# Cross-attention block with gated feed-forward layer over sixteen batches

A Trainium2 kernel in raw Bass, and a series of changes to it. Each change is traced through the code, then its result is given.

The kernel sends sixteen batches through layer norm, cross-attention, an output projection with residual, a second norm and a gated feed-forward layer. Every engine runs turns -3 to 18, the middle nine in a hardware loop, and a turn's eight steps work on several batches at different stages. Large weights and activations are split into high and low parts. Scores are computed once for their maximum and again with that shift carried by two extra rows of `qs` against rows of ones in `ks`. TensorE jobs share four PSUM banks in the order of `JOBS`, batch buffers rotate over three slots, and counting semaphores order the engines and the DMAs.

## The inputs

The reference program's inputs, by name, type and shape:

~~~text
x: float32 [16, 256, 256]
ctx_1024: float32 [16, 120, 256]
L0_xattn_Wq: float32 [256, 256]
L0_xattn_bq: float32 [256]
L0_xattn_Wk: float32 [256, 256]
L0_xattn_bk: float32 [256]
L0_xattn_Wv: float32 [256, 256]
L0_xattn_bv: float32 [256]
L0_xattn_Wo: float32 [256, 256]
L0_xattn_bo: float32 [256]
L0_xattn_temperature: float32 [16, 1, 1]
L0_ffn_w_gate: int32 [768, 256]
L0_ffn_w_up: int32 [768, 256]
L0_ffn_w_down: int32 [256, 768]
~~~

## The kernel

This version passes the check below.

~~~python
import concourse.bass as bass
from concourse import mybir
from contextlib import ExitStack
F32 = mybir.dt.float32
F32R = mybir.dt.float32r
BF16 = mybir.dt.bfloat16
I32 = mybir.dt.int32
ALU = mybir.AluOpType
ACT = mybir.ActivationFunctionType
AX = mybir.AxisListType
P = 128
RING = 3
FIRST, LAST = -3, 18
LOOP_FROM, LOOP_TURNS = 4, 3
JOBS = [
    (0, "k", 0, 2, 0), (0, "gateup", 3, -3, 1), (0, "normT1", 0, 2, 2),
    (1, "wo", 0, -2, 0), (1, "gateup", 4, -3, 1),
    (2, "shift", 0, 0, 2), (2, "gateup", 5, -3, 0),
    (3, "q", 0, 2, 1), (3, "v", 0, 2, 2),
    (4, "down", 0, -3, 3), (4, "normT2", 0, -2, 0),
    (5, "down", 1, -3, 1), (5, "gateup", 0, -2, 2),
    (6, "attQ", 0, -1, 3), (6, "attQ", 1, -1, 0), (6, "gateup", 1, -2, 1),
    (7, "gateup", 2, -2, 2), (7, "attT", 0, -1, 3),
]
STEPS = 8
class Batch:
    def __init__(self, loop, c):
        self.loop, self.c = loop, c
    def __add__(self, d):
        return Batch(self.loop, self.c + d)
    @property
    def slot(self):
        return self.c % RING
    def exists(self, n_batches):
        return self.loop is not None or 0 <= self.c < n_batches
    def count(self, per, k):
        c = self.c * per + k
        assert self.loop is None or c > 0, (self.c, per, k)
        return c if self.loop is None else self.loop * (RING * per) + c
    def slot_count(self, per, k):
        c = (self.c // RING) * per + k
        assert self.loop is None or c > 0, (self.c, per, k)
        return c if self.loop is None else self.loop * per + c
    def number(self):
        return self.c if self.loop is None else self.loop * RING + self.c
def at_least(eng, sem, value):
    if not (isinstance(value, int) and value <= 0):
        eng.wait_ge(sem, value)
def turns(eng, turn):
    for c in range(FIRST, LOOP_FROM):
        turn(Batch(None, c))
    with eng.Fori(0, LOOP_TURNS) as j:
        for u in range(RING):
            turn(Batch(j, LOOP_FROM + u))
    for c in range(LOOP_FROM + RING * LOOP_TURNS, LAST + 1):
        turn(Batch(None, c))
def build(nc, x, ctx, wqT, bq, wkT, bk, wvT, bv, woT, bo, temp, tempc, wgT, wuT, wdT, out):
    NB, NQ, C = x.shape
    NKV = ctx.shape[2]
    H = temp.shape[0]
    D = C // H
    HID = wgT.shape[1]
    CC = C // P
    QT = NQ // P
    HC = H // CC
    FC = HID // P
    VW = 2 * D
    HQ = 4
    SCALE = float(D) ** -0.5
    EPS = 1e-5
    DEQ = 1.0 / 127.0
    HG = 2
    AG = H * QT // STEPS
    Q_PARTS = (0, 1, 0, 2, 0, 1)
    K_PARTS = (0, 0, 1, 0, 2, 1)
    KS_ROWS = len(Q_PARTS) * D
    assert CC == 2 and QT == 2 and H * 16 == C and FC == 6 and NB == 16
    assert H == HG * STEPS and AG * NKV <= 512
    es = ExitStack()
    with es:
        def sb(name, shape, dt=F32):
            return es.enter_context(nc.sbuf_tensor(name, shape, dt))
        def psum(name, shape):
            return es.enter_context(nc.psum_tensor(name, shape, F32))
        def sem(name):
            return es.enter_context(nc.semaphore(name))
        wq = sb("wq", [P, 2, CC, C], F32R)
        wk = sb("wk", [P, 2, CC, C], F32R)
        wv = sb("wv", [P, 2, CC, C], F32R)
        wo = sb("wo", [P, 2, CC, C], F32R)
        wg = sb("wg", [P, 2, CC, HID], F32R)
        wu = sb("wu", [P, 2, CC, HID], F32R)
        wd = sb("wd", [P, 2, FC, C], F32R)
        temp_row = sb("temp_row", [P, H])
        temp_col = sb("temp_col", [P, CC])
        bq_col = sb("bq_col", [P, CC])
        bk_col = sb("bk_col", [P, CC])
        bv_row = sb("bv_row", [P, C])
        bo_row = sb("bo_row", [P, C])
        ident = sb("ident", [P, P])
        wide_max = sb("wide_max", [P, 3])
        wide_any = sb("wide_any", [P, 1])
        ones_col = sb("ones_col", [P, 1])
        wide_int = sb("wide_int", [1, 1], I32)
        minus_half = sb("minus_half", [P, QT])
        eps_col = sb("eps_col", [P, QT])
        x_tok = sb("x_tok", [P, RING, QT, C])
        x_res = sb("x_res", [P, RING, QT, C])
        ctx_raw = sb("ctx_raw", [P, RING, CC, NKV])
        ctxT = sb("ctxT", [P, 2, CC, NKV], F32R)
        stats = sb("stats", [P, 2, QT, 6])
        meanvar = sb("meanvar", [P, 2, QT, 2])
        vareps = sb("vareps", [P, 2, QT])
        rstd = sb("rstd", [P, 2, QT])
        xn1 = sb("xn1", [P, QT, C])
        xn2 = sb("xn2", [P, QT, C])
        xn1T = sb("xn1T", [P, 2, CC, NQ], F32R)
        xn2T = sb("xn2T", [P, 2, CC, NQ], F32R)
        q3 = sb("q3", [P, 3, CC, NQ], BF16)
        k3 = sb("k3", [P, 3, CC, NKV], BF16)
        q_rest = sb("q_rest", [P, CC, NQ])
        k_rest = sb("k_rest", [P, CC, NKV])
        qs = [sb(f"qs{r}", [KS_ROWS + 2, H, NQ], BF16) for r in range(RING)]
        ks = [sb(f"ks{r}", [KS_ROWS + 2, H, NKV], BF16) for r in range(RING)]
        v_one = [sb(f"v_one{r}", [NKV, H, VW]) for r in range(RING)]
        negmax = sb("negmax", [P, RING, QT, H])
        shiftT = sb("shiftT", [H, 2, NQ], BF16)
        probs = sb("probs", [P, 4, HG * NQ])
        pv_T = sb("pv_T", [P, H // HQ, NQ])
        rsum = sb("rsum", [P, QT, H])
        att = sb("att", [P, QT, C])
        attT = sb("attT", [P, 2, CC, NQ], F32R)
        x1 = sb("x1", [P, RING, QT, C])
        tanh_g = sb("tanh_g", [P, 2, NQ])
        hid = sb("hid", [P, 2, NQ])
        hidT = sb("hidT", [P, 2, FC, NQ], F32R)
        y = sb("y", [P, RING, QT, C])
        raw_w = probs[:].rearrange("p a (b c) -> p a b c", c=C)
        raw_i = y[:].bitcast(I32).rearrange("p r t c -> p (r t c)")
        raw_f = x1[:].rearrange("p r t c -> p (r t c)")
        ps_a = psum("ps_a", [P, 512])
        ps_b = psum("ps_b", [P, 512])
        ps_o = psum("ps_o", [P, H // HQ, NQ])
        ps_w = [psum(f"ps_w{b}", [P, 512]) for b in range(4)]
        weight_in = {k: sem(f"w{k}_in") for k in "kqvo"}
        temp_in, bias_in = sem("temp_in"), sem("bias_in")
        gate_in, up_in, down_in = sem("gate_in"), sem("up_in"), sem("down_in")
        x_in = [sem(f"x_in{r}") for r in range(RING)]
        xres_in = [sem(f"xres_in{r}") for r in range(RING)]
        ctx_in = [sem(f"ctx_in{r}") for r in range(RING)]
        qs_in = [sem(f"qs_in{r}") for r in range(RING)]
        ks_in = [sem(f"ks_in{r}") for r in range(RING)]
        shift_in = [sem(f"shift_in{r}") for r in range(RING)]
        stored = [sem(f"stored{r}") for r in range(RING)]
        consts_done = sem("consts_done")
        ident_done = sem("ident_done")
        temp_step = sem("temp_step")
        w_ready = {k: sem(f"w{k}_ready") for k in "kqvo"}
        wide_got, wide_col, wide_sum, wide_set = sem("wide_got"), sem("wide_col"), sem("wide_sum"), sem("wide_set")
        gint_f, gint_hi, gint_lo = sem("gint_f"), sem("gint_hi"), sem("gint_lo")
        full = {k: sem(f"{k}_full") for k in ("shift", "normT2", "down", "gateup", "normT1", "q", "attQ", "attT", "k", "v", "wo")}
        a_full, b_full, pv_done = sem("a_full"), sem("b_full"), sem("pv_done")
        hi = {k: sem(f"{k}_hi") for k in ("shift", "normT2", "normT1", "q", "attT", "k", "ctx", "hid")}
        mid = {k: sem(f"{k}_mid") for k in ("q", "k")}
        pv_copied = sem("pv_copied")
        exp_done, tanh_done = sem("exp_done"), sem("tanh_done")
        emptied = {k: sem(f"{k}_emptied") for k in ("shift", "normT2", "down", "gateup", "normT1", "q", "attQ", "attT", "k", "v", "wo")}
        a_max, rsum_done = sem("a_max"), sem("rsum_done")
        stats1, stats2 = sem("stats1"), sem("stats2")
        var1, var2 = sem("var1"), sem("var2")
        xn1_done, xn2_done = sem("xn1_done"), sem("xn2_done")
        gated_done = sem("gated_done")
        eps1, eps2 = sem("eps1"), sem("eps2")
        rstd1, rstd2 = sem("rstd1"), sem("rstd2")
        ctx_lo, hid_lo, xres_done = sem("ctx_lo"), sem("hid_lo"), sem("xres_done")
        lowest = {k: sem(f"{k}_lowest") for k in ("q", "k")}
        per_batch = {"gateup": FC, "down": QT, "attQ": QT}
        PV = H // HQ
        def job_count(kind, idx, n):
            return n.count(per_batch.get(kind, 1), idx + 1)
        def job_before(pos, i):
            bank, back = JOBS[pos][4], 0
            while True:
                pos -= 1
                if pos < 0:
                    pos, back = pos + len(JOBS), back + 1
                if (i + -back).c < FIRST - 1:
                    return None
                _, kind, idx, off, its_bank = JOBS[pos]
                n = i + (off - back)
                if its_bank == bank and n.exists(NB):
                    return kind, idx, n
        def bank_of(kind, idx):
            return next(ps_w[bank] for _, k, x_, _, bank in JOBS if (k, x_) == (kind, idx))
        def hidden_chunk(i, g):
            return (i + -2, g - 5) if g >= 5 else (i + -3, g + 3) if g <= 2 else (None, 0)
        def first_pass(i, g):
            return (i + 1, g - 2) if g >= 2 else (i, g + 6)
        def second_pass(i, g):
            return (i, g - 4) if g >= 4 else (i + -1, g + 4)
        block = es.enter_context(nc.Block())
        @block.sync
        def _(sp):
            def row(v):
                return v.rearrange("(a n) -> a n", a=1)
            def load_weight(k, w):
                sp.dma_start(raw_w[:, "kqvo".index(k)], w.rearrange("(c p) n -> p c n", p=P)).then_inc(weight_in[k], 16)
            def load_x_and_ctx(n):
                at_least(sp, ctx_lo, (n + -RING).count(1, 1))
                sp.dma_start(ctx_raw[:, n.slot], ctx[n.number()].rearrange("(c p) k -> p c k", p=P)).then_inc(ctx_in[n.slot], 16)
                at_least(sp, xn1_done, (n + -RING).count(1, 1))
                sp.dma_start(x_tok[:, n.slot], x[n.number()].rearrange("(t p) c -> p t c", p=P)).then_inc(x_in[n.slot], 16)
            load_weight("k", wkT)
            load_x_and_ctx(Batch(None, 0))
            sp.dma_start(temp_row[:], temp.rearrange("h a b -> (a b) h").to_broadcast([P, H])).then_inc(temp_in, 16)
            sp.dma_start(temp_col[:], tempc).then_inc(temp_in, 16)
            sp.dma_start(bq_col[:], bq).then_inc(temp_in, 16)
            load_weight("q", wqT)
            sp.dma_start(bk_col[:], bk).then_inc(bias_in, 16)
            sp.dma_start(bv_row[:], row(bv).to_broadcast([P, C])).then_inc(bias_in, 16)
            sp.dma_start(bo_row[:], row(bo).to_broadcast([P, C])).then_inc(bias_in, 16)
            load_weight("v", wvT)
            load_weight("o", woT)
            def stack(kind, n, t, dst, arrived, parts):
                if kind == "k":
                    at_least(sp, b_full, (n + -RING).count(STEPS, STEPS))
                for part, ready in enumerate((hi, mid, lowest)):
                    sp.wait_ge(ready[kind], n.count(1, 1))
                    for r in range(len(parts)):
                        if parts[r] == part:
                            sp.dma_start(dst[n.slot][r * D:(r + 1) * D], t[:, part]).then_inc(arrived[n.slot], 16)
            def turn(i):
                if i.exists(NB):
                    sp.wait_ge(emptied["shift"], i.count(1, 1))
                    for part in range(2):
                        sp.dma_start(qs[i.slot][KS_ROWS + part:KS_ROWS + part + 1], shiftT[:, part]).then_inc(shift_in[i.slot], 16)
                n = i + 3
                if n.exists(NB) and (n.loop is not None or n.c > 0):
                    load_x_and_ctx(n)
                if (i + 2).exists(NB):
                    stack("k", i + 2, k3, ks, ks_in, K_PARTS)
                if i.exists(NB):
                    at_least(sp, emptied["wo"], (i + -RING).count(1, 1))
                    sp.dma_start(x_res[:, i.slot], x[i.number()].rearrange("(t p) c -> p t c", p=P)).then_inc(xres_in[i.slot], 16)
                if (i + 2).exists(NB):
                    stack("q", i + 2, q3, qs, qs_in, Q_PARTS)
                n = i + -3
                if n.exists(NB):
                    sp.wait_ge(emptied["down"], n.count(QT, QT))
                    sp.dma_start(out[n.number()].rearrange("(t p) c -> p t c", p=P), y[:, n.slot]).then_inc(stored[n.slot], 16)
            for r in range(RING):
                sp.sem_inc(stored[r], 16)
            turns(sp, turn)
            for r in range(RING):
                sp.wait_ge(stored[r], 16 * (1 + len(range(r, NB, RING))))
        @block.gpsimd
        def _(pool):
            nc.gpsimd.memset(ident[:], 0.0).then_inc(ident_done, 1)
            pool.wait_ge(ident_done, 1)
            nc.gpsimd.affine_select(out=ident[:], in_=ident[:], compare_op=ALU.not_equal, fill=1.0, base=0,
                                    pattern=[[-1, P]], channel_multiplier=1).then_inc(ident_done, 1)
            nc.gpsimd.memset(minus_half[:], -0.5)
            nc.gpsimd.memset(eps_col[:], EPS)
            nc.gpsimd.memset(ones_col[:], 1.0)
            for r in range(RING):
                nc.gpsimd.memset(v_one[r][:], 1.0)
                last = nc.gpsimd.memset(ks[r][:], 1.0)
            last.then_inc(consts_done, 1)
            pool.wait_ge(consts_done, 1)
            def integer_weight_lo(k, w):
                pool.wait_ge(gint_hi, k + 1)
                flat = w[:, 1].rearrange("p c n -> p (c n)")
                nc.gpsimd.tensor_tensor(flat, raw_f, w[:, 0].bitcast(F32).rearrange("p c n -> p (c n)"),
                                        ALU.subtract).then_inc(gint_lo, 1)
            def rsqrt(which, n, got, eps_sem, out_sem):
                pool.wait_ge(got, n.count(1, 1))
                nc.gpsimd.tensor_tensor(vareps[:, which], meanvar[:, which, :, 1], eps_col[:], ALU.add).then_inc(eps_sem, 1)
                pool.wait_ge(eps_sem, n.count(1, 1))
                nc.gpsimd.tensor_tensor(rstd[:, which], vareps[:, which], minus_half[:], ALU.pow).then_inc(out_sem, 1)
            def hidden_lo(n, f):
                pool.wait_ge(hi["hid"], n.count(FC, f + 1))
                nc.gpsimd.tensor_tensor(hidT[:, 1, f], hid[:, f % 2], hidT[:, 0, f].bitcast(F32), ALU.subtract).then_inc(hid_lo, 1)
            def third(kind, n, t, rest):
                pool.wait_ge(mid[kind], n.count(1, 1))
                nc.gpsimd.tensor_tensor(t[:, 2], rest[:], t[:, 1], ALU.subtract).then_inc(lowest[kind], 1)
            def turn(i):
                early, late, ahead = i + -3, i + -2, i + 2
                if early.exists(NB):
                    hidden_lo(early, 2)
                if ahead.exists(NB):
                    third("k", ahead, k3, k_rest)
                if early.exists(NB):
                    hidden_lo(early, 3)
                    hidden_lo(early, 4)
                if late.exists(NB):
                    rsqrt(1, late, var2, eps2, rstd2)
                if early.exists(NB):
                    hidden_lo(early, 5)
                if ahead.exists(NB):
                    third("q", ahead, q3, q_rest)
                n = i + 3
                if n.exists(NB):
                    pool.wait_ge(hi["ctx"], n.count(1, 1))
                    nc.gpsimd.tensor_tensor(ctxT[:, 1], ctx_raw[:, n.slot], ctxT[:, 0].bitcast(F32), ALU.subtract).then_inc(ctx_lo, 1)
                if i.exists(NB):
                    pool.wait_ge(xres_in[i.slot], i.slot_count(1, 1) * 16)
                    if i.c == 0:
                        pool.wait_ge(bias_in, 16 * 3)
                    for t in range(QT):
                        last = nc.gpsimd.tensor_tensor(x_res[:, i.slot, t], x_res[:, i.slot, t], bo_row[:], ALU.add)
                    last.then_inc(xres_done, 1)
                if n.exists(NB):
                    rsqrt(0, n, var1, eps1, rstd1)
                if late.exists(NB):
                    hidden_lo(late, 0)
                if late.exists(NB):
                    hidden_lo(late, 1)
                if i.loop is None and -2 <= i.c <= 0:
                    integer_weight_lo(i.c + 2, (wg, wu, wd)[i.c + 2])
            turns(pool, turn)
        @block.scalar
        def _(act):
            def integer_weight(k):
                arrived, w = ((gate_in, wg), (up_in, wu), (down_in, wd))[k]
                act.wait_ge(arrived, 16)
                at_least(act, gint_lo, k)
                nc.scalar.activation(raw_f, raw_i, ACT.Copy).then_inc(gint_f, 1)
                act.wait_ge(gint_f, k + 1)
                nc.scalar.activation(w[:, 0].rearrange("p c n -> p (c n)"), raw_f, ACT.Copy).then_inc(gint_hi, 1)
                if k == 0:
                    act.dma_start(raw_i.rearrange("p (c n) -> p c n", c=CC), wuT.rearrange("(c p) n -> p c n", p=P)).then_inc(up_in, 16)
                if k == 1:
                    act.dma_start(raw_i.rearrange("p (c n) -> p c n", c=FC), wdT.rearrange("(c p) n -> p c n", p=P)).then_inc(down_in, 16)
            def high(kind, n, dst, src):
                act.wait_ge(full[kind], n.count(1, 1))
                nc.scalar.activation(dst, src, ACT.Copy).then_inc(hi[kind], 1)
            def highest(kind, n, t, w, bias, arrived):
                if n.loop is not None or n.c > 0:
                    act.wait_ge(arrived[(n + -1).slot], (n + -1).slot_count(1, 1) * (6 * 16))
                if kind == "k" and n.c == 0:
                    act.wait_ge(bias_in, 16 * 3)
                act.wait_ge(full[kind], n.count(1, 1))
                for c in range(CC):
                    last = nc.scalar.activation(t[:, 0, c], bank_of(kind, 0)[:, c * w:(c + 1) * w], ACT.Identity, bias=bias[:, c:c + 1])
                last.then_inc(hi[kind], 1)
            def middle(kind, n, t, rest):
                act.wait_ge(emptied[kind], n.count(1, 1))
                nc.scalar.activation(t[:, 1], rest[:], ACT.Copy).then_inc(mid[kind], 1)
            def hidden_hi(n, f):
                if f == 0:
                    at_least(act, full["down"], (n + -1).count(QT, QT))
                act.wait_ge(emptied["gateup"], n.count(FC, f + 1))
                nc.scalar.activation(hidT[:, 0, f], hid[:, f % 2], ACT.Copy).then_inc(hi["hid"], 1)
            def turn(i):
                for g in range(STEPS):
                    n, gb = second_pass(i, g)
                    if n.exists(NB):
                        if gb % 2 == 0:
                            at_least(act, pv_done, n.count(PV, gb // 2 - 1))
                        act.wait_ge(b_full, n.count(STEPS, gb + 1))
                        nc.scalar.activation(probs[0:NKV, gb % 4], ps_b[0:NKV], ACT.Exp).then_inc(exp_done, 1)
                    if g == 2 and i.exists(NB):
                        if i.loop is not None or i.c > 0:
                            act.wait_ge(shift_in[(i + -1).slot], (i + -1).slot_count(1, 1) * 32)
                        act.wait_ge(full["shift"], i.count(1, 1))
                        nc.scalar.activation(shiftT[:, 0], bank_of("shift", 0)[0:H, 0:NQ], ACT.Copy).then_inc(hi["shift"], 1)
                    if g == 0 and (i + 2).exists(NB):
                        highest("k", i + 2, k3, NKV, bk_col, ks_in)
                    if g == 3 and (i + 2).exists(NB):
                        highest("q", i + 2, q3, NQ, bq_col, qs_in)
                    if g == 5 and (i + -1).exists(NB):
                        at_least(act, full["attQ"], (i + -2).count(QT, QT))
                        act.wait_ge(pv_done, (i + -1).count(PV, PV))
                        nc.scalar.activation(pv_T[:], ps_o[:], ACT.Copy).then_inc(pv_copied, 1)
                    n, f = hidden_chunk(i, g)
                    if n and n.exists(NB):
                        act.wait_ge(full["gateup"], n.count(FC, f + 1))
                        at_least(act, gated_done, n.count(FC, f - 1))
                        nc.scalar.activation(tanh_g[:, f % 2], bank_of("gateup", f)[:, 0:NQ], ACT.Tanh, scale=DEQ / 2).then_inc(tanh_done, 1)
                    n, f = hidden_chunk(i, g - 1) if g else hidden_chunk(i + -1, STEPS - 1)
                    if n and n.exists(NB):
                        hidden_hi(n, f)
                    if g == 0 and (i + 2).exists(NB):
                        at_least(act, full["q"], (i + 1).count(1, 1))
                        high("normT1", i + 2, xn1T[:, 0].rearrange("p c q -> p (c q)"), bank_of("normT1", 0)[:])
                    if g == 1 and (i + 2).exists(NB):
                        middle("k", i + 2, k3, k_rest)
                    if g == 4 and (i + 2).exists(NB):
                        middle("q", i + 2, q3, q_rest)
                    if g == 4 and (i + -2).exists(NB):
                        at_least(act, full["gateup"], (i + -3).count(FC, FC))
                        high("normT2", i + -2, xn2T[:, 0].rearrange("p c q -> p (c q)"), bank_of("normT2", 0)[:])
                    n = i + 3
                    if g == 4 and n.exists(NB):
                        act.wait_ge(ctx_in[n.slot], n.slot_count(1, 1) * 16)
                        at_least(act, full["v"], (n + -1).count(1, 1))
                        nc.scalar.activation(ctxT[:, 0], ctx_raw[:, n.slot], ACT.Copy).then_inc(hi["ctx"], 1)
                    if g == 7 and (i + -1).exists(NB):
                        at_least(act, full["wo"], (i + -2).count(1, 1))
                        high("attT", i + -1, attT[:, 0].rearrange("p c q -> p (c q)"), bank_of("attT", 0)[:])
                if i.loop is None and i.c == FIRST:
                    act.dma_start(raw_i.rearrange("p (c n) -> p c n", c=CC), wgT.rearrange("(c p) n -> p c n", p=P)).then_inc(gate_in, 16)
                if i.loop is None and -2 <= i.c <= 0:
                    integer_weight(i.c + 2)
            turns(act, turn)
        @block.vector
        def _(dve):
            def split_weight(k, w):
                raw = raw_w[:, "kqvo".index(k)]
                nc.vector.tensor_copy(w[:, 0], raw).then_inc(w_ready[k], 1)
                dve.wait_ge(w_ready[k], 1)
                nc.vector.tensor_tensor(w[:, 1], raw, w[:, 0].bitcast(F32), ALU.subtract).then_inc(w_ready[k], 1)
            def scale_query_weight():
                dve.wait_ge(temp_in, 16 * 3)
                nc.vector.reciprocal(temp_row[:], temp_row[:])
                nc.vector.reciprocal(temp_col[:], temp_col[:]).then_inc(temp_step, 1)
                dve.wait_ge(temp_step, 1)
                nc.vector.tensor_scalar_mul(temp_row[:], temp_row[:], SCALE)
                nc.vector.tensor_scalar_mul(temp_col[:], temp_col[:], SCALE).then_inc(temp_step, 1)
                dve.wait_ge(temp_step, 2)
                nc.vector.tensor_mul(bq_col[:], bq_col[:], temp_col[:])
                dve.wait_ge(weight_in["q"], 16)
                for c in range(CC):
                    for m in range(CC):
                        part = raw_w[:, "kqvo".index("q"), c, m * P:(m + 1) * P].rearrange("p (d h) -> p d h", d=D)
                        last = nc.vector.tensor_tensor(part, part, temp_row[:, m * HC:(m + 1) * HC].unsqueeze(1).to_broadcast([P, D, HC]), ALU.mult)
                last.then_inc(temp_step, 1)
                dve.wait_ge(temp_step, 3)
            dve.wait_ge(weight_in["k"], 16)
            split_weight("k", wk)
            def low(kind, n, dst, src, hi_part):
                dve.wait_ge(hi[kind], n.count(1, 1))
                nc.vector.tensor_tensor(dst, src, hi_part, ALU.subtract).then_inc(emptied[kind], 1)
            def rest_of(kind, n, t, rest, w, bias):
                at_least(dve, lowest[kind], (n + -1).count(1, 1))
                dve.wait_ge(hi[kind], n.count(1, 1))
                for c in range(CC):
                    last = nc.vector.scalar_tensor_tensor(rest[:, c], bank_of(kind, 0)[:, c * w:(c + 1) * w], bias[:, c:c + 1],
                                                          t[:, 0, c], ALU.add, ALU.subtract)
                last.then_inc(emptied[kind], 1)
            def norm_stats(which, src, n, stats_sem):
                for t in range(QT):
                    last = nc.vector.bn_stats(stats[:, which, t], src[:, t])
                last.then_inc(stats_sem, 1)
            def norm_var(which, n, var_sem):
                for t in range(QT):
                    last = nc.vector.bn_aggr(meanvar[:, which, t], stats[:, which, t])
                last.then_inc(var_sem, 1)
            def norm_apply(which, src, dst, n, rstd_sem, done):
                dve.wait_ge(rstd_sem, n.count(1, 1))
                for t in range(QT):
                    last = nc.vector.tensor_scalar(dst[:, t], src[:, t], meanvar[:, which, t, 0:1], rstd[:, which, t:t + 1],
                                                   ALU.subtract, ALU.mult)
                last.then_inc(done, 1)
            def flat(t):
                return t.rearrange("p c q -> p (c q)")
            def down(n, t):
                dve.wait_ge(full["down"], n.count(QT, t + 1))
                if t == 0:
                    at_least(dve, stored[n.slot], (n + -RING).slot_count(1, 2) * 16)
                nc.vector.scalar_tensor_tensor(y[:, n.slot, t], bank_of("down", t)[:, 0:C], 0.5 * DEQ * DEQ * DEQ, x1[:, n.slot, t],
                                               ALU.mult, ALU.add).then_inc(emptied["down"], 1)
            def look_for_wide(w, k):
                dve.wait_ge(gint_lo, k + 1)
                nc.vector.tensor_reduce(wide_max[:, k:k + 1], w[:, 1].bitcast(F32).rearrange("p c n -> p (c n)"), AX.X, ALU.max,
                                        apply_absolute_value=True).then_inc(wide_got, 1)
            def tell_if_wide():
                dve.wait_ge(wide_got, 3)
                nc.vector.reduce_max(wide_any[:], wide_max[:], AX.X).then_inc(wide_got, 1)
                dve.wait_ge(wide_got, 4)
                dve.wait_ge(consts_done, 1)
                nc.vector.tensor_scalar(wide_any[:], wide_any[:], 0.0, None, ALU.is_gt).then_inc(wide_col, 1)
            def turn(i):
                if i.loop is None and i.c == -2:
                    scale_query_weight()
                    split_weight("q", wq)
                    dve.wait_ge(weight_in["v"], 16)
                    split_weight("v", wv)
                if i.loop is None and i.c == -1:
                    dve.wait_ge(weight_in["o"], 16)
                    split_weight("o", wo)
                for g in range(STEPS):
                    if g == 5 and i.loop is None and -1 <= i.c <= 1:
                        look_for_wide((wg, wu, wd)[i.c + 1], i.c + 1)
                    if g == 6 and i.loop is None and i.c == 1:
                        tell_if_wide()
                    if i.loop is None and i.c == 1 and g == STEPS - 1:
                        dve.wait_ge(wide_sum, 1)
                        nc.vector.tensor_copy(wide_int[:], ps_a[0:1, 0:1]).then_inc(wide_set, 1)
                    n, ga = first_pass(i, g)
                    if n.exists(NB):
                        if ga == 0:
                            at_least(dve, full["shift"], (n + -RING).count(1, 1))
                        dve.wait_ge(a_full, n.count(STEPS, ga + 1))
                        qt, h0 = ga * AG // H, ga * AG % H
                        nc.vector.tensor_reduce(negmax[:, n.slot, qt, h0:h0 + AG], ps_a[:, 0:AG * NKV].rearrange("p (h k) -> p h k", h=AG),
                                                AX.X, ALU.max, negate=True).then_inc(a_max, 1)
                    if g == 2 and i.exists(NB):
                        low("shift", i, shiftT[:, 1], bank_of("shift", 0)[0:H, 0:NQ], shiftT[:, 0])
                    if g == 0 and (i + 2).exists(NB):
                        rest_of("k", i + 2, k3, k_rest, NKV, bk_col)
                    if g == 1 and (i + -2).exists(NB):
                        m = i + -2
                        dve.wait_ge(full["wo"], m.count(1, 1))
                        dve.wait_ge(xres_done, m.count(1, 1))
                        if m.c == 0:
                            dve.wait_ge(gint_lo, 3)
                        nc.vector.tensor_tensor(flat(x1[:, m.slot]), bank_of("wo", 0)[:], flat(x_res[:, m.slot]), ALU.add).then_inc(emptied["wo"], 1)
                        dve.wait_ge(emptied["wo"], m.count(1, 1))
                        norm_stats(1, x1[:, m.slot], m, stats2)
                        dve.wait_ge(stats2, m.count(1, 1))
                    if g == 2 and (i + -2).exists(NB):
                        norm_var(1, i + -2, var2)
                    if g == 3 and (i + 2).exists(NB):
                        rest_of("q", i + 2, q3, q_rest, NQ, bq_col)
                    if (g == 4 or g == 5) and (i + -3).exists(NB):
                        down(i + -3, g - 4)
                    if g == 4 and (i + -2).exists(NB):
                        low("normT2", i + -2, flat(xn2T[:, 1]), bank_of("normT2", 0)[:], flat(xn2T[:, 0]).bitcast(F32))
                    if g == 4 and (i + 2).exists(NB):
                        m = i + 2
                        if m.c == 0:
                            dve.wait_ge(consts_done, 1)
                        at_least(dve, pv_done, (m + -RING).count(PV, PV))
                        dve.wait_ge(full["v"], m.count(1, 1))
                        nc.vector.tensor_tensor(v_one[m.slot][:, :, 0:D], bank_of("v", 0)[0:NKV, 0:C].rearrange("p (h d) -> p h d", d=D),
                                                bv_row[0:NKV].rearrange("p (h d) -> p h d", d=D), ALU.add).then_inc(emptied["v"], 1)
                    if g == 5 and (i + 3).exists(NB):
                        m = i + 3
                        dve.wait_ge(x_in[m.slot], m.slot_count(1, 1) * 16)
                        norm_stats(0, x_tok[:, m.slot], m, stats1)
                        dve.wait_ge(stats1, m.count(1, 1))
                    if g == 6 and (i + 3).exists(NB):
                        norm_var(0, i + 3, var1)
                    if g == 6 and (i + -1).exists(NB):
                        m = i + -1
                        at_least(dve, full["attT"], (m + -1).count(1, 1))
                        for t in range(QT):
                            o = bank_of("attQ", t)[:].rearrange("p (h v) -> p h v", v=VW)
                            dve.wait_ge(full["attQ"], m.count(QT, t + 1))
                            nc.vector.reciprocal(rsum[:, t], o[:, :, D]).then_inc(rsum_done, 1)
                            dve.wait_ge(rsum_done, m.count(QT, t + 1))
                            nc.vector.tensor_tensor(att[:, t].rearrange("p (h d) -> p h d", d=D), o[:, :, 0:D],
                                                    rsum[:, t].unsqueeze(2).to_broadcast([P, H, D]), ALU.mult).then_inc(emptied["attQ"], 1)
                    n, f = hidden_chunk(i, g)
                    if n and n.exists(NB):
                        ps = bank_of("gateup", f)
                        at_least(dve, hid_lo, n.count(FC, f - 1))
                        dve.wait_ge(tanh_done, n.count(FC, f + 1))
                        nc.vector.scalar_tensor_tensor(hid[:, f % 2], tanh_g[:, f % 2], 1.0, ps[:, 0:NQ], ALU.add, ALU.mult).then_inc(gated_done, 1)
                        dve.wait_ge(gated_done, n.count(FC, f + 1))
                        nc.vector.tensor_tensor(hid[:, f % 2], hid[:, f % 2], ps[:, NQ:2 * NQ], ALU.mult).then_inc(emptied["gateup"], 1)
                    if g == 0 and (i + 2).exists(NB):
                        low("normT1", i + 2, flat(xn1T[:, 1]), bank_of("normT1", 0)[:], flat(xn1T[:, 0]).bitcast(F32))
                    if g == 3 and (i + -2).exists(NB):
                        at_least(dve, full["normT2"], (i + -3).count(1, 1))
                        norm_apply(1, x1[:, (i + -2).slot], xn2, i + -2, rstd2, xn2_done)
                    if g == 7 and (i + 3).exists(NB):
                        at_least(dve, full["normT1"], (i + 2).count(1, 1))
                        norm_apply(0, x_tok[:, (i + 3).slot], xn1, i + 3, rstd1, xn1_done)
                    if g == 7 and (i + -1).exists(NB):
                        low("attT", i + -1, flat(attT[:, 1]), bank_of("attT", 0)[:], flat(attT[:, 0]).bitcast(F32))
            turns(dve, turn)
        @block.tensor
        def _(pe):
            PARTS = [(0, 0), (1, 0), (0, 1)]
            pe.wait_ge(ident_done, 2)
            def product(dst, pairs):
                for k, (lhsT, rhs) in enumerate(pairs):
                    last = nc.tensor.matmul(dst, lhsT, rhs, start=(k == 0), stop=(k == len(pairs) - 1))
                return last
            def integer_product(first, if_wide, rest):
                for k, (dst, lhsT, rhs) in enumerate(first):
                    nc.tensor.matmul(dst, lhsT, rhs, start=(k == 0), stop=False, skip_group_check=True)
                with pe.If(wide[0] != 0):
                    for dst, lhsT, rhs in if_wide:
                        nc.tensor.matmul(dst, lhsT, rhs, start=False, stop=False, skip_group_check=True)
                for k, (dst, lhsT, rhs) in enumerate(rest):
                    last = nc.tensor.matmul(dst, lhsT, rhs, start=False, stop=(k == len(rest) - 1), skip_group_check=True)
                return last
            def transposes(ps, src):
                for c in range(CC):
                    for t in range(QT):
                        last = nc.tensor.transpose(ps[:, c * NQ + t * P:c * NQ + (t + 1) * P], src[:, t, c * P:(c + 1) * P], ident[:])
                return last
            def job(kind, idx, n, ps):
                if kind == "shift":
                    pe.wait_ge(a_max, n.count(STEPS, STEPS))
                    for t in range(QT):
                        last = nc.tensor.transpose(ps[0:H, t * P:(t + 1) * P], negmax[:, n.slot, t], ident[:])
                elif kind == "normT1":
                    pe.wait_ge(xn1_done, n.count(1, 1))
                    last = transposes(ps, xn1)
                elif kind == "normT2":
                    pe.wait_ge(xn2_done, n.count(1, 1))
                    last = transposes(ps, xn2)
                elif kind == "attT":
                    pe.wait_ge(emptied["attQ"], n.count(QT, QT))
                    last = transposes(ps, att)
                elif kind == "attQ":
                    if idx == 0:
                        pe.wait_ge(pv_copied, n.count(1, 1))
                    for k in range(PV):
                        last = nc.tensor.transpose(ps[:, k * P:(k + 1) * P], pv_T[:, k, idx * P:(idx + 1) * P], ident[:])
                elif kind == "q":
                    if n.c == 0:
                        pe.wait_ge(w_ready["q"], 2)
                    pe.wait_ge(emptied["normT1"], n.count(1, 1))
                    for m in range(CC):
                        last = product(ps[:, m * NQ:(m + 1) * NQ],
                                       [(wq[:, a, c, m * P:(m + 1) * P], xn1T[:, b, c]) for a, b in PARTS for c in range(CC)])
                elif kind == "k":
                    if n.c == 0:
                        pe.wait_ge(w_ready["k"], 2)
                    pe.wait_ge(ctx_lo, n.count(1, 1))
                    for m in range(CC):
                        last = product(ps[:, m * NKV:(m + 1) * NKV],
                                       [(wk[:, a, c, m * P:(m + 1) * P], ctxT[:, b, c]) for a, b in PARTS for c in range(CC)])
                elif kind == "v":
                    if n.c == 0:
                        pe.wait_ge(w_ready["v"], 2)
                    last = product(ps[0:NKV, 0:C], [(ctxT[:, a, c], wv[:, b, c]) for a, b in PARTS for c in range(CC)])
                elif kind == "wo":
                    if n.c == 0:
                        pe.wait_ge(w_ready["o"], 2)
                    pe.wait_ge(emptied["attT"], n.count(1, 1))
                    for t in range(QT):
                        last = product(ps[:, t * C:(t + 1) * C],
                                       [(attT[:, a, c, t * P:(t + 1) * P], wo[:, b, c]) for a, b in PARTS for c in range(CC)])
                elif kind == "gateup":
                    if idx == 0:
                        pe.wait_ge(emptied["normT2"], n.count(1, 1))
                    def terms(parts, c):
                        return [(ps[:, k * NQ:(k + 1) * NQ], w[:, a, c, idx * P:(idx + 1) * P], xn2T[:, b, c]) for a, b in parts for k, w in enumerate((wg, wu))]
                    last = integer_product(terms([(0, 0)], 0), terms([(1, 0)], 0) + terms([(1, 0)], 1), terms([(0, 0)], 1) + terms([(0, 1)], 0) + terms([(0, 1)], 1))
                elif kind == "down":
                    if idx == 0:
                        pe.wait_ge(hid_lo, n.count(FC, FC))
                    def terms(a, b, chunks):
                        return [(ps[:, 0:C], hidT[:, a, f, idx * P:(idx + 1) * P], wd[:, b, f]) for f in chunks]
                    last = integer_product(terms(0, 0, range(1)), terms(0, 1, range(FC)), terms(0, 0, range(1, FC)) + terms(1, 0, range(FC)))
                last.then_inc(full[kind], 1)
            wide = []
            def turn(i):
                for g in range(STEPS):
                    if i.loop is None and i.c == 1 and g == STEPS - 1:
                        pe.wait_ge(wide_col, 1)
                        pe.wait_ge(a_max, (i + 1).count(STEPS, g - 2))
                        nc.tensor.matmul(ps_a[0:1, 0:1], wide_any[:], ones_col[:], start=True, stop=True).then_inc(wide_sum, 1)
                        pe.wait_ge(wide_set, 1)
                        wide.append(pe.value_load(wide_int[0:1, 0:1]))
                    n, ga = first_pass(i, g)
                    if n.exists(NB):
                        if ga == 0:
                            pe.wait_ge(qs_in[n.slot], n.slot_count(1, 1) * (6 * 16))
                            pe.wait_ge(ks_in[n.slot], n.slot_count(1, 1) * (6 * 16))
                        at_least(pe, a_max, n.count(STEPS, ga))
                        qt, h0 = ga * AG // H, ga * AG % H
                        for k in range(AG):
                            last = nc.tensor.matmul(ps_a[:, k * NKV:(k + 1) * NKV], qs[n.slot][0:KS_ROWS, h0 + k, qt * P:(qt + 1) * P],
                                                    ks[n.slot][0:KS_ROWS, h0 + k], start=True, stop=True)
                        last.then_inc(a_full, 1)
                    n, gb = second_pass(i, g)
                    if n.exists(NB):
                        if gb == 0:
                            pe.wait_ge(shift_in[n.slot], n.slot_count(1, 1) * 32)
                        at_least(pe, exp_done, n.count(STEPS, gb))
                        for k in range(HG):
                            last = nc.tensor.matmul(ps_b[0:NKV, k * NQ:(k + 1) * NQ], ks[n.slot][:, gb * HG + k], qs[n.slot][:, gb * HG + k],
                                                    start=True, stop=True)
                        last.then_inc(b_full, 1)
                    for pos, (step, kind, idx, off, bank) in enumerate(JOBS):
                        if step == g and (i + off).exists(NB):
                            before = job_before(pos, i)
                            if before:
                                pe.wait_ge(emptied[before[0]], job_count(*before))
                            job(kind, idx, i + off, ps_w[bank])
                    n, gb = (n, gb - 1) if gb else (n + -1, STEPS - 1)
                    if gb % 2 and n.exists(NB):
                        pe.wait_ge(exp_done, n.count(STEPS, gb + 1))
                        if gb == 1:
                            pe.wait_ge(emptied["v"], n.count(1, 1))
                            at_least(pe, pv_copied, (n + -1).count(1, 1))
                        for k in range(HQ):
                            last = nc.tensor.matmul(ps_o[k * VW:(k + 1) * VW, gb // 2], v_one[n.slot][:, gb // 2 * HQ + k],
                                                    probs[0:NKV, (gb - 1 + k // HG) % 4, k % HG * NQ:(k % HG + 1) * NQ], start=True, stop=True)
                        last.then_inc(pv_done, 1)
            turns(pe, turn)
_ORDER = ["x", "ctx", "wqT", "bq", "wkT", "bk", "wvT", "bv", "woT", "bo", "temp", "tempc", "wgT", "wuT", "wdT"]
def kernel(**inputs):
    import numpy as np
    import concourse.bacc as bacc
    from concourse.bass_utils import run_bass_kernel_spmd as run
    a = {k.replace("L0_xattn_", "").replace("L0_ffn_", ""): np.asarray(v) for k, v in inputs.items()}
    heads = a["temperature"].size
    d = a["Wq"].shape[0] // heads
    def by_depth(v):
        return v.reshape(*v.shape[:-1], -1, P // d, d).swapaxes(-1, -2).reshape(v.shape)
    def chunks(v):
        return by_depth(v).reshape(-1, P).T
    def head_order(v):
        return v.reshape(-1, P // d, d, *v.shape[1:]).swapaxes(0, 1).reshape(v.shape)
    data = {
        "x": a["x"], "ctx": a["ctx_1024"].transpose(0, 2, 1),
        "wqT": by_depth(a["Wq"].T), "bq": chunks(a["bq"]), "wkT": by_depth(a["Wk"].T), "bk": chunks(a["bk"]), "wvT": head_order(a["Wv"]).T, "bv": head_order(a["bv"]),
        "woT": head_order(a["Wo"].T), "bo": a["bo"], "temp": a["temperature"],
        "tempc": chunks(np.repeat(a["temperature"], d)),
        "wgT": a["w_gate"].T, "wuT": a["w_up"].T, "wdT": a["w_down"].T,
    }
    data = {k: np.ascontiguousarray(v) for k, v in data.items()}
    nc = bacc.Bacc("TRN2", target_bir_lowering=False, num_devices=1)
    args = [nc.dram_tensor(k, data[k].shape, mybir.dt.from_np(data[k].dtype), kind="ExternalInput").ap() for k in _ORDER]
    y = nc.dram_tensor("out", data["x"].shape, F32, kind="ExternalOutput").ap()
    build(nc, *args, y)
    r = run(nc, [data], core_ids=[0])
    return r.results[0]["out"]
~~~

## The check

Each version is built for the chip and then run in the instruction-level simulator with its race detector on. The run must end, and the outputs must be finite and agree with the reference within bounds. A version can fail by a data race (a PSUM bank conflict among them), a semaphore race, a deadlock, NaN or inf, wrong values, a read of memory that it has not written, or a refusal by the build. The simulator fills memory that was never written with NaN and refuses most reads of bytes that still belong to an earlier tile.

## Change 1, to the kernel above

~~~diff
--- before.py
+++ after.py
@@ -155,6 +155,7 @@
         consts_done = sem("consts_done")
         ident_done = sem("ident_done")
         temp_step = sem("temp_step")
+        ones_set = sem("ones_set")
         w_ready = {k: sem(f"w{k}_ready") for k in "kqvo"}
         wide_got, wide_col, wide_sum, wide_set = sem("wide_got"), sem("wide_col"), sem("wide_sum"), sem("wide_set")
         gint_f, gint_hi, gint_lo = sem("gint_f"), sem("gint_hi"), sem("gint_lo")
@@ -261,11 +262,7 @@
                                     pattern=[[-1, P]], channel_multiplier=1).then_inc(ident_done, 1)
             nc.gpsimd.memset(minus_half[:], -0.5)
             nc.gpsimd.memset(eps_col[:], EPS)
-            nc.gpsimd.memset(ones_col[:], 1.0)
-            for r in range(RING):
-                nc.gpsimd.memset(v_one[r][:], 1.0)
-                last = nc.gpsimd.memset(ks[r][:], 1.0)
-            last.then_inc(consts_done, 1)
+            nc.gpsimd.memset(ones_col[:], 1.0).then_inc(consts_done, 1)
             pool.wait_ge(consts_done, 1)
             def integer_weight_lo(k, w):
                 pool.wait_ge(gint_hi, k + 1)
@@ -426,6 +423,10 @@
                         last = nc.vector.tensor_tensor(part, part, temp_row[:, m * HC:(m + 1) * HC].unsqueeze(1).to_broadcast([P, D, HC]), ALU.mult)
                 last.then_inc(temp_step, 1)
                 dve.wait_ge(temp_step, 3)
+            for r in range(RING):
+                nc.vector.memset(v_one[r][:], 1.0)
+                last = nc.vector.memset(ks[r][KS_ROWS:], 1.0)
+            last.then_inc(ones_set, 1)
             dve.wait_ge(weight_in["k"], 16)
             split_weight("k", wk)
             def low(kind, n, dst, src, hi_part):
@@ -480,8 +481,6 @@
                     dve.wait_ge(weight_in["o"], 16)
                     split_weight("o", wo)
                 for g in range(STEPS):
-                    if g == 5 and i.loop is None and -1 <= i.c <= 1:
-                        look_for_wide((wg, wu, wd)[i.c + 1], i.c + 1)
                     if g == 6 and i.loop is None and i.c == 1:
                         tell_if_wide()
                     if i.loop is None and i.c == 1 and g == STEPS - 1:
@@ -511,6 +510,8 @@
                         dve.wait_ge(stats2, m.count(1, 1))
                     if g == 2 and (i + -2).exists(NB):
                         norm_var(1, i + -2, var2)
+                    if g == 3 and i.loop is None and -1 <= i.c <= 1:
+                        look_for_wide((wg, wu, wd)[i.c + 1], i.c + 1)
                     if g == 3 and (i + 2).exists(NB):
                         rest_of("q", i + 2, q3, q_rest, NQ, bq_col)
                     if (g == 4 or g == 5) and (i + -3).exists(NB):
@@ -520,7 +521,7 @@
                     if g == 4 and (i + 2).exists(NB):
                         m = i + 2
                         if m.c == 0:
-                            dve.wait_ge(consts_done, 1)
+                            dve.wait_ge(ones_set, 1)
                         at_least(dve, pv_done, (m + -RING).count(PV, PV))
                         dve.wait_ge(full["v"], m.count(1, 1))
                         nc.vector.tensor_tensor(v_one[m.slot][:, :, 0:D], bank_of("v", 0)[0:NKV, 0:C].rearrange("p (h d) -> p h d", d=D),
@@ -662,6 +663,8 @@
                         last.then_inc(a_full, 1)
                     n, gb = second_pass(i, g)
                     if n.exists(NB):
+                        if gb == 0 and n.c == 0:
+                            pe.wait_ge(ones_set, 1)
                         if gb == 0:
                             pe.wait_ge(shift_in[n.slot], n.slot_count(1, 1) * 32)
                         at_least(pe, exp_done, n.count(STEPS, gb))
~~~

The change moves the memsets of `v_one` and of the `ks` rows from `KS_ROWS` to the vector queue under `ones_set`, and moves `look_for_wide` to step 3. Two things are to be checked: whether every access to those ones is ordered after the memsets, with the other `ks` rows filled by DMA, and whether each `gint_lo` count awaited at step 3 is reached without later vector work.

`KS_ROWS` is 6 * 16 = 96, and `stack` fills rows 0 to 95 of `ks` by DMA; the first pass reads only those. Rows 96 and 97 are written by the vector memsets alone. PE reads them first in the second pass of batch 0, behind `pe.wait_ge(ones_set, 1)`. That count is raised on the last of six memsets, and the Trainium skill's TensorE page gives VectorE a strict FIFO queue, so all three slots are covered. For `v_one`, the first `tensor_tensor` into columns 0 to 15 waits for `ones_set`, and PE's `ps_o` matmuls wait for `emptied["v"]` behind it. The ones are ordered.

`look_for_wide` for k runs in turn k - 1 and awaits `gint_lo` at k + 1. GpSimd raises that at the end of turn k - 2, after ScalarE's `integer_weight(k)` there. For k = 2 the vector work they need ends inside turn 0, such as `norm_var` for `var1` in step 6. Step 3 of turn 1 comes after it, so the wait is met, and `wide_got` still reaches 3 before `tell_if_wide`.

Verdict: it passes the check.

Result: the version passed the check.

## Change 2, to the kernel above

~~~diff
--- before.py
+++ after.py
@@ -14,8 +14,8 @@
 LOOP_FROM, LOOP_TURNS = 4, 3
 JOBS = [
     (0, "k", 0, 2, 0), (0, "gateup", 3, -3, 1), (0, "normT1", 0, 2, 2),
-    (1, "wo", 0, -2, 0), (1, "gateup", 4, -3, 1),
-    (2, "shift", 0, 0, 2), (2, "gateup", 5, -3, 0),
+    (1, "wo", 0, -2, 0), (1, "gateup", 4, -3, 1), (1, "shift", 0, 0, 2),
+    (2, "gateup", 5, -3, 0),
     (3, "q", 0, 2, 1), (3, "v", 0, 2, 2),
     (4, "down", 0, -3, 3), (4, "normT2", 0, -2, 0),
     (5, "down", 1, -3, 1), (5, "gateup", 0, -2, 2),
@@ -111,6 +111,9 @@
         stats = sb("stats", [P, 2, QT, 6])
         meanvar = sb("meanvar", [P, 2, QT, 2])
         vareps = sb("vareps", [P, 2, QT])
+        minus_mean = sb("minus_mean", [P, 2, QT])
+        shift_ln = sb("shift_ln", [P, 2, QT])
+        zero_col = sb("zero_col", [P, QT])
         rstd = sb("rstd", [P, 2, QT])
         xn1 = sb("xn1", [P, QT, C])
         xn2 = sb("xn2", [P, QT, C])
@@ -143,7 +146,7 @@
         ps_o = psum("ps_o", [P, H // HQ, NQ])
         ps_w = [psum(f"ps_w{b}", [P, 512]) for b in range(4)]
         weight_in = {k: sem(f"w{k}_in") for k in "kqvo"}
-        temp_in, bias_in = sem("temp_in"), sem("bias_in")
+        bk_in, temp_in, bias_in = sem("bk_in"), sem("temp_in"), sem("bias_in")
         gate_in, up_in, down_in = sem("gate_in"), sem("up_in"), sem("down_in")
         x_in = [sem(f"x_in{r}") for r in range(RING)]
         xres_in = [sem(f"xres_in{r}") for r in range(RING)]
@@ -155,6 +158,7 @@
         consts_done = sem("consts_done")
         ident_done = sem("ident_done")
         temp_step = sem("temp_step")
+        k_ones_set, v_ones_set = sem("k_ones_set"), sem("v_ones_set")
         w_ready = {k: sem(f"w{k}_ready") for k in "kqvo"}
         wide_got, wide_col, wide_sum, wide_set = sem("wide_got"), sem("wide_col"), sem("wide_sum"), sem("wide_set")
         gint_f, gint_hi, gint_lo = sem("gint_f"), sem("gint_hi"), sem("gint_lo")
~~~

The change moves the "shift" entry of `JOBS` from step 2 to step 1 and declares three small buffers and three semaphores that nothing uses yet. Two things are to be checked: whether the earlier transposes still follow the last `a_max` of their batch and the emptying of `ps_w[2]`, and whether every wait that PE now meets in step 1 can be met without later PE work.

The "shift" entry keeps its position in the list; only its step number falls from 2 to 1. Its job still begins with `pe.wait_ge(a_max, n.count(STEPS, STEPS))`, which is 8 * (i + 1), all eight reductions of batch i. `job_before` still names "normT1" of batch i + 2 as the last user of `ps_w[2]`, or "gateup" 2 of batch i - 3 once batch i + 2 is past the end. `low` raises `emptied["normT1"]` after waiting for ScalarE's read, so the bank is free. The transposes remain ordered.

In step 1 PE issues the first pass for `ga` = 7 and raises `a_full` before it reaches its jobs. VectorE performs that reduction first in its own step 1. To get there it needs nothing from PE later than step 0: `ga` = 6, "k", "gateup" 3 and "normT1" are all issued by PE in step 0. `emptied["normT1"]` also comes from VectorE's step 0, fed by ScalarE's step 0. No wait leads to a later PE instruction, so PE advances.

Verdict: it passes the check.

Result: the version passed the check.

## Change 3, on top of change 1

~~~diff
--- before.py
+++ after.py
@@ -521,7 +521,7 @@
                     if g == 4 and (i + 2).exists(NB):
                         m = i + 2
                         if m.c == 0:
-                            dve.wait_ge(ones_set, 1)
+                            dve.wait_ge(consts_done, 1)
                         at_least(dve, pv_done, (m + -RING).count(PV, PV))
                         dve.wait_ge(full["v"], m.count(1, 1))
                         nc.vector.tensor_tensor(v_one[m.slot][:, :, 0:D], bank_of("v", 0)[0:NKV, 0:C].rearrange("p (h d) -> p h d", d=D),
~~~

The change makes the first write of V into `v_one` wait for `consts_done`, which GpSimd raises, in place of `ones_set`. Two things are to be checked: whether the vector queue's memsets of `v_one` are ordered before that `tensor_tensor` by something other than `ones_set`, and whether `emptied["v"]` still tells PE that the ones in `v_one` are in place.

The six vector memsets are queued ahead of `split_weight("k", wk)`. There `tensor_copy` raises `w_ready["k"]`, and the vector queue itself executes `dve.wait_ge(w_ready[k], 1)`. The Trainium skill's TensorE page gives VectorE a strict FIFO queue, so once that copy has completed, the memsets ahead of it have too. This wait stands before any turn, while the first `tensor_tensor` into `v_one` is in step 4 of turn -2. The memsets are ordered before that write without `ones_set`. The new wait can be met: GpSimd raises `consts_done` on the memset of `ones_col`, ahead of which it waits only for `ident_done`.

That `tensor_tensor` writes columns 0 to 15 of 32 and raises `emptied["v"]`. Columns 16 to 31 keep the memset's ones, completed earlier on the same queue. PE waits for `emptied["v"]` at `gb` = 1 before the first `ps_o` matmuls of each batch. It has also passed `pe.wait_ge(ones_set, 1)` before the second pass of batch 0. Both show PE that the ones are in place, for all three slots.

Verdict: it passes the check.

Result: the version passed the check.

## Change 4, on top of change 1

~~~diff
--- before.py
+++ after.py
@@ -663,8 +663,6 @@
                         last.then_inc(a_full, 1)
                     n, gb = second_pass(i, g)
                     if n.exists(NB):
-                        if gb == 0 and n.c == 0:
-                            pe.wait_ge(ones_set, 1)
                         if gb == 0:
                             pe.wait_ge(shift_in[n.slot], n.slot_count(1, 1) * 32)
                         at_least(pe, exp_done, n.count(STEPS, gb))
~~~

The change removes PE's wait on `ones_set` before the second pass of batch 0. Two things are to be checked: whether PE's remaining waits, such as those on `w_ready["k"]` and `shift_in`, order the vector memsets of the `ks` rows from `KS_ROWS` before the `ps_b` matmuls, and whether the same holds for the slots that batches 1 and 2 use.

PE's "k" job for batch 0, in step 0 of turn -2, executes `pe.wait_ge(w_ready["k"], 2)`. The second increment comes from the `tensor_tensor` in `split_weight("k", wk)`, which VectorE issues only after `dve.wait_ge(w_ready[k], 1)`, the completion of the `tensor_copy` before it. All six memsets stand ahead of that copy on the vector queue, which is strict FIFO by the Trainium skill's TensorE page. PE has therefore seen the memsets complete two turns before the first `ps_b` matmul, in step 4 of turn 0. `shift_in` at 32 adds the two DMA'd rows of `qs`.

Batches 1 and 2 use slots 1 and 2 in the second pass from turns 1 and 2. The loop `for r in range(RING)` set rows 96 and 97 of all three `ks` buffers before that same copy, so one wait covers every slot. Later `stack` DMAs write rows 0 to 95 only, and nothing rewrites the ones. PE's program order carries the wait forward, and the removed line ordered nothing further.

Verdict: it passes the check.

Result: the version passed the check.
